# A change to a kernel

A Trainium2 kernel in raw Bass. Each change is traced through the code before it is run; then its result is given, and at the end why.

## The inputs

From the reference program:

~~~python
kernel_name = 'mk_xattn_seq_d4_seqx_r4_80d237'
~~~

The reference program's inputs, by name, type and shape:

~~~text
x: float32 [4, 512, 512]
ctx_2048: float32 [4, 512, 512]
mask_Bx1xSxS2_ff0: float32 [4, 1, 512, 512]
mask_1x1xSxS2_fc1: float32 [1, 1, 512, 512]
mask_Bx1xSxS2_ff1: float32 [4, 1, 512, 512]
L0_xattn_Wq: float32 [512, 512]
L0_xattn_bq: float32 [512]
L0_xattn_Wk: float32 [512, 128]
L0_xattn_bk: float32 [128]
L0_xattn_Wv: float32 [512, 128]
L0_xattn_bv: float32 [128]
L0_xattn_Wo: float32 [512, 512]
L0_xattn_bo: float32 [512]
L0_xattn_gamma: float32 [512]
L0_xattn_beta: float32 [512]
L1_xattn_ln1_s: float32 [512]
L1_xattn_ln1_b: float32 [512]
L1_xattn_w_qkv: float32 [512, 1536]
L1_xattn_b_qkv: float32 [1536]
L1_xattn_w_ao: float32 [512, 512]
L1_xattn_b_ao: float32 [512]
L1_xattn_ln2_s: float32 [512]
L1_xattn_ln2_b: float32 [512]
L1_xattn_w_q: float32 [512, 512]
L1_xattn_b_q: float32 [512]
L1_xattn_w_kv: float32 [512, 1024]
L1_xattn_b_kv: float32 [1024]
L1_xattn_w_co: float32 [512, 512]
L1_xattn_b_co: float32 [512]
L1_xattn_ln3_s: float32 [512]
L1_xattn_ln3_b: float32 [512]
L1_xattn_w1: float32 [512, 2048]
L1_xattn_b1: float32 [2048]
L1_xattn_w2: float32 [2048, 512]
L1_xattn_b2: float32 [512]
L2_xattn_ln1_w: float32 [512]
L2_xattn_ln1_b: float32 [512]
L2_xattn_ln2_w: float32 [512]
L2_xattn_ln2_b: float32 [512]
L2_xattn_maa_x: float32 [512]
L2_xattn_maa_w1: float32 [512, 160]
L2_xattn_maa_w2: float32 [5, 32, 512]
L2_xattn_maa_stack: float32 [1, 5, 512]
L2_xattn_time_decay: float32 [512]
L2_xattn_td_w1: float32 [512, 64]
L2_xattn_td_w2: float32 [64, 512]
L2_xattn_u: float32 [32, 16, 1]
L2_xattn_Wr: float32 [512, 512]
L2_xattn_Wk: float32 [512, 512]
L2_xattn_Wv: float32 [512, 512]
L2_xattn_Wg: float32 [512, 512]
L2_xattn_Wo: float32 [512, 512]
L2_xattn_gn_w: float32 [512]
L2_xattn_gn_b: float32 [512]
L2_xattn_ffn_maa_k: float32 [512]
L2_xattn_ffn_maa_r: float32 [512]
L2_xattn_Wfk: float32 [512, 512]
L2_xattn_Wfr: float32 [512, 512]
L2_xattn_Wfv: float32 [512, 512]
L3_xattn_ln1_w: float32 [512]
L3_xattn_ln1_b: float32 [512]
L3_xattn_ln2_w: float32 [512]
L3_xattn_ln2_b: float32 [512]
L3_xattn_maa_x: float32 [512]
L3_xattn_maa_w1: float32 [512, 160]
L3_xattn_maa_w2: float32 [5, 32, 512]
L3_xattn_maa_stack: float32 [5, 512]
L3_xattn_time_decay: float32 [512]
L3_xattn_decay_w1: float32 [512, 64]
L3_xattn_decay_w2: float32 [64, 512]
L3_xattn_faaaa: float32 [32, 16]
L3_xattn_Wr: float32 [512, 512]
L3_xattn_Wk: float32 [512, 512]
L3_xattn_Wv: float32 [512, 512]
L3_xattn_Wg: float32 [512, 512]
L3_xattn_Wo: float32 [512, 512]
L3_xattn_gn_w: float32 [512]
L3_xattn_gn_b: float32 [512]
L3_xattn_ffn_maa_k: float32 [512]
L3_xattn_ffn_maa_r: float32 [512]
L3_xattn_ffn_Wk: float32 [512, 512]
L3_xattn_ffn_Wr: float32 [512, 512]
L3_xattn_ffn_Wv: float32 [512, 512]
~~~

## The kernel

This version passes the check below. Parts that the changes do not touch are left out, as marked.

~~~python
from contextlib import ExitStack
import concourse.bass as bass
from concourse import mybir
F32 = mybir.dt.float32
F32R = mybir.dt.float32r
ALU = mybir.AluOpType
ACT = mybir.ActivationFunctionType
AX = mybir.AxisListType
P = 128
B, L, H = 4, 512, 512
C = H // P
FFN = 4
WSLOTS = 3
# ... lines 14 to 39 left out
    def reach(self, *label):
        self.count += 1
        assert label not in self.marks, label
        self.marks[label] = self.count
        return self.sem, 1
    def when(self, *label):
        return self.sem, (self.known[label] if self.known is not None else 1)
class Ring:
    def __init__(self, known):
        self.labels, self.known = [], known
    def take(self, *label):
        self.labels.append(label)
        n = len(self.labels) - 1
        return RING0 + n % RING, self.labels[n - RING] if n >= RING else None
    def bank(self, *label):
        return RING0 + (self.known[label] if self.known is not None else 0) % RING
SIGNALS = ['tile_ready', 'scores_ready', 'context_ready', 'mlp_ready', 'vb_ready', 'reduced',
           'act_emptied', 'dve_emptied', 'exp_done', 'act_done', 'scores_taken', 'dve_done', 'inverse_done',
           'pool_done', 'normalised']
LOADS = ['x_in', 'xT_in', 'ctx_in', 'rows_in', 'mask0_in', 'mask1_in', 'mask2_in', 's0_in', 'mixers_in', 'stack0', 'stack1', 'x_stored']
def build(nc, a, known, samples=B):
    base = -(-nc.sbuf_base // 32) * 32
    top = nc.sbuf_usable_end
    def place(name, shape, offset, dt=F32):
        n = 1
        for s in shape[1:]:
            n *= s
        assert base + offset + 4 * n <= top, (name, offset + 4 * n)
        return nc.alloc_sbuf_tensor_at(name, shape, dt, offset=base + offset), offset + -(-4 * n // 32) * 32
    at = 0
    x, at = place('x', [P, C, H], at)
    ctxT, at = place('ctxT', [P, C, L], at)
    wring, at = place('wring', [P, WSLOTS, C * H], at)
    maskA, at = place('maskA', [P, C, L], at)
    maskB, at = place('maskB', [P, C, L], at)
    neg, at = place('neg', [P, C, L], at)
    khi0, _ = place('khi0', [P, L], at - 4 * C * L, F32R)
    klo0, _ = place('klo0', [P, L], at - 4 * (C - 1) * L, F32R)
    cols, at = place('cols', [P, C * len(VECTORS)], at)
    scaled, at = place('scaled', [P, 3 * C], at)
    ident, at = place('ident', [P, P], at)
    ones_block, at = place('ones_block', [P, P], at)
    permute, at = place('permute', [P, P], at)
    centre, at = place('centre', [P, P], at)
    gather, at = place('gather', [P, 4, 32], at)
    stats, at = place('stats', [P, C, 6], at)
    moments, at = place('moments', [P, C, 2], at)
    rstd, at = place('rstd', [P, C], at)
    varep, at = place('varep', [P, C], at)
    minus_half, at = place('minus_half', [P, 32], at)
    top_common = at
    rows, at = place('rows', [P, NROWS, H], at)
    srcT, at = place('srcT', [P, C, L], at)
    v1, at = place('v1', [P, C, H], at)
    v0, _ = place('v0', [P, C, 8, 32], at - 8192)
    oT, at = place('oT', [P, C, L], at)
    probs, at = place('probs', [P, PSLOTS, C, L], at)
    xn, _ = place('xn', [P, C, H], at - 4 * PSLOTS * C * L)
    pT, at = place('pT', [P, 4, C, L], at)
# ... lines 99 to 101 left out
    mlp_w, _ = place('mlp_w', [P, 2, 2, C * H], at, F32R)
    qstack, at = place('qstack', [96, 2, 4, L], at, F32R)
    kstack, at = place('kstack', [96, 2, 4, L], at, F32R)
    split, at = place('split', [P, 2, L], at)
    hi, at = place('hi', [P, 4, L], at, F32R)
    lo, at = place('lo', [P, 4, L], at, F32R)
    row_max, at = place('row_max', [P, PSLOTS, C], at)
    row_sum, at = place('row_sum', [P, PSLOTS, C], at)
    row_inv, at = place('row_inv', [P, PSLOTS, C], at)
    at = top_common
    xa, at = place('xa', [P, C, L + 1], at)
    sx, at = place('sx', [P, C, L], at)
    mix, at = place('mix', [P, 4, C, L], at)
    xn2, _ = place('xn2', [P, C, H], at - 16 * C * L)
    centred, _ = place('centred', [P, C, H], at - 16 * C * L)
    squared, _ = place('squared', [P, C, H], at - 12 * C * L)
    ffn_w, _ = place('ffn_w', [P, 2, 2, C * H], at, F32R)
# ... lines 119 to 125 stand in the diff
    vT, at = place('vT', [P, 2, L], at)
    vhi, at = place('vhi', [P, 2, L], at, F32R)
# ... lines 128 to 140 stand in the diff
    ginv, at = place('ginv', [P, C, 32], at)
    with ExitStack() as stack:
        ps = stack.enter_context(nc.psum_tensor('ps', [P, 8, 512], F32))
        sems = {n: stack.enter_context(nc.semaphore(n)) for n in SIGNALS + LOADS + [f'w{i}' for i in range(WSLOTS)]}
        setup_in = stack.enter_context(nc.semaphore('setup_in'))
        sig = {n: Signal(sems[n], (known or {}).get(n)) for n in SIGNALS}
        ring = Ring((known or {}).get('ring'))
        S = sig
        tile_ready, act_emptied, dve_emptied = S['tile_ready'], S['act_emptied'], S['dve_emptied']
        act_done, dve_done, pool_done = S['act_done'], S['dve_done'], S['pool_done']
# ... lines 151 to 162 left out
        with nc.Block() as block:
            @block.gpsimd
            def _(pool):
                pool.memset(minus_half[:, :], -0.5).then_inc(sems['x_stored'], 16)
# ... lines 167 to 170 left out
        def evac_wait(pe, label):
            if label in (act_emptied.known or {}):
                pe.wait_ge(*act_emptied.when(*label))
            else:
                pe.wait_ge(*dve_emptied.when(*label))
        def take(pe, *label):
            bank, before = ring.take(*label)
            if before is not None:
                evac_wait(pe, before)
            return ps[:, bank, :]
# ... lines 181 to 183 left out
        def w_wait(pe, name):
            n = uses[name]
            pe.wait_ge(sems[f'w{n % WSLOTS}'], 16 * (n // WSLOTS + 1))
        loaded = [WSLOTS]
        def load_weights(sp, upto, freed):
            while loaded[0] <= uses[upto]:
                n = loaded[0]
                sp.wait_ge(*freed(BLOCKS[n - WSLOTS]))
                sp.dma_start(wring[:, n % WSLOTS, :], a['blocks'][n]).then_inc(sems[f'w{n % WSLOTS}'], 16)
                loaded[0] += 1
# ... lines 194 to 210 left out
        def freed(name):
# ... lines 212 to 215 left out
        def act_w(act, name, *first):
# ... lines 217 to 223 left out
            nc.scalar.activation(w_parts(name)[0], weights(name), ACT.Copy).then_inc(*act_done.reach('whi', name))
        def pool_w(pool, name):
            pool.wait_ge(*act_done.when('whi', name))
            high, low = w_parts(name)
            nc.gpsimd.tensor_tensor(low, weights(name), high.bitcast(F32), ALU.subtract).then_inc(*pool_done.reach('wlo', name))
        def parts_wait(pe, name):
            pe.wait_ge(*act_done.when('whi', name))
# ... lines 231 to 233 left out
        def to_T3(pe, tile, name, src, oc, fin, ready=None):
# ... lines 235 to 240 left out
            m.then_inc(*fin)
        def to_N3(pe, tile, name, src, tc, fin=None, ready=None, begins=True, ends=True):
# ... lines 243 to 248 left out
            if fin is not None:
                m.then_inc(*fin)
            return m
        def to_T(pe, tile, w, src, oc, base_=0, fin=None, fcs=range(C), ready=None):
# ... lines 253 to 257 left out
            if C - 1 in fcs:
                m.then_inc(*fin)
        def to_N(pe, tile, w, src, tc, n=H, base_=0, fin=None, ready=None):
# ... lines 261 to 265 left out
            m.then_inc(*fin)
# ... lines 267 to 270 left out
        def dve_normalise(dve, tag, tc, out):
            dve.wait_ge(*pool_done.when('rstd', tag, tc))
            nc.vector.tensor_scalar(out[:, tc, :], x[:, tc, :], moments[:, tc, 0:1], rstd[:, tc:tc + 1],
                                    ALU.subtract, ALU.mult).then_inc(*dve_done.reach('xn', tag, tc))
        def dve_norm(dve, tag, out, before, after=None):
# ... lines 276 to 291 left out
        def pe_turn(pe, tag, src, what, wait, matrix=None):
# ... lines 293 to 299 left out
        def pe_norm_turn(pe, tag, src):
# ... lines 301 to 303 left out
            pe_turn(pe, tag, src, 'lnT', wait)
        def act_norm(act, tag, out, wcol, bcol, shift=0, parts=False):
            for c in range(C):
                act.wait_ge(*tile_ready.when('lnT', tag, c))
                nc.scalar.activation(out[:, c, shift:shift + L], ps[:, ring.bank('lnT', tag, c), :], ACT.Identity,
                                     bias=col(bcol, c), scale=col(wcol, c)).then_inc(*act_emptied.reach('lnT', tag, c))
                if parts:
                    act.wait_ge(*act_emptied.when('lnT', tag, c))
                    nc.scalar.activation(hi[:, c, :], out[:, c, :], ACT.Copy).then_inc(*act_done.reach('srcT_hi', c))
# ... lines 313 to 339 left out
        def pe_k(pe, A, g, fcs=range(C), tile=None, ready=None):
            label = ('k', A.tag) if A.shared else ('k', A.tag, g)
            tile = take(pe, *label) if tile is None else tile
            to_T(pe, tile, weights(A.kblk), A.src, 0 if A.shared else g, base_=A.koff, fcs=fcs, ready=ready,
                 fin=tile_ready.reach(*label) if C - 1 in fcs else None)
            return tile
        def pe_values(pe, A, tiles=range(C)):
            w_wait(pe, A.vblk)
            for tc in tiles:
                to_N(pe, take(pe, 'v', A.tag, tc), weights(A.vblk), A.src, tc, n=A.vcols, base_=A.voff,
                     fin=tile_ready.reach('v', A.tag, tc))
# ... lines 351 to 356 left out
        def pe_attention(pe, A):
# ... lines 358 to 374 left out
            part = None
            for n in range(A.heads + LAG + 1):
# ... lines 377 to 383 left out
                for kc in range(C):
# ... lines 385 to 412 left out
                    if not A.shared and g + 2 < A.groups and kc < 2 and i < 2:
                        part = (pe_q, pe_k)[i](pe, A, g + 2, fcs=(2 * kc, 2 * kc + 1), tile=None if kc == 0 else part)
# ... lines 415 to 427 left out
        def sp_stack(sp, A, g, kinds='qk'):
            t, s = A.tag, sems[f'stack{g % 2}']
# ... lines 430 to 435 left out
            for kind in kinds:
# ... lines 437 to 442 left out
                for part, order in enumerate((0, 1, 0) if kind == 'q' else (0, 0, 1)):
                    r = part * A.hd
                    if A.shared:
                        src = (hi, lo)[order][16 * g:16 * g + 16, 0:4, :] if kind == 'q' else (khi0, klo0)[order][16 * g:16 * g + 16, :]
                        dst = buf[r:r + 16, g % 2, :, :] if kind == 'q' else buf[r:r + 16, g % 2, 0, :]
                        copy(dst, src).then_inc(s, 16)
# ... lines 449 to 452 left out
        def act_split(act, A, kind, g):
# ... lines 454 to 462 left out
            nc.scalar.activation(split[:, s, :], ps[:, ring.bank(*label), :], ACT.Identity, bias=bias,
                                 scale=A.scale if kind == 'q' else 1.0).then_inc(*act_emptied.reach(*label))
            if not A.shared and g >= 2:
                act.wait_ge(sems[f'stack{g % 2}'], stack_total(A, g - 2))
            act.wait_ge(*act_emptied.when(*label))
            nc.scalar.activation(A.parts(kind, g)[0], split[:, s, :], ACT.Copy).then_inc(*act_done.reach(f'{kind}hi', t, g))
        last_split = {}
        def pool_split(pool, A, kind, g):
            t, s = A.tag, 0 if kind == 'q' else 1
            high, low = A.parts(kind, g)
            pool.wait_ge(*act_done.when(f'{kind}hi', t, g))
            nc.gpsimd.tensor_tensor(low, split[:, s, :], high.bitcast(F32), ALU.subtract)\
                .then_inc(*pool_done.reach(f'{kind}lo', t, g))
        def act_attention(act, A):
            t = A.tag
            if t == 1:
                act.wait_ge(sems['stack0'], stack_total(A0, 6))
                act.wait_ge(sems['stack1'], stack_total(A0, 7))
# ... lines 481 to 486 left out
            def empty(m, kc):
# ... lines 488 to 492 left out
                nc.scalar.activation(pT[:, m % 4, kc, :], ps[:, ring.bank('pT', t, m, kc), :], ACT.Copy)\
                    .then_inc(*act_emptied.reach('pT', t, m, kc))
# ... lines 495 to 499 left out
            for n in range(A.heads + LAG + 1):
                g, i = divmod(n, 4)
                m = n - LAG
                if m >= 5 and (m - 1) % 4 == 0 and (not A.shared or (m // 4) % 2 == 0):
# ... lines 504 to 506 left out
                    nc.scalar.activation(oT[:, c, :], ps[:, OBANK, :], ACT.Copy).then_inc(*act_done.reach('context', t, c))
# ... lines 508 to 516 left out
            nc.scalar.activation(oT[:, c, :], ps[:, OBANK, :], ACT.Copy).then_inc(*act_done.reach('context', t, c))
        def dve_values(dve, A, tiles):
            t = A.tag
            if t < 2:
                dve.wait_ge(sems['rows_in'], 16 * (t + 1))
# ... lines 522 to 536 left out
        def dve_attention(dve, A):
# ... lines 538 to 540 left out
            dve.wait_ge(sems['mask%d_in' % t], 16)
# ... lines 542 to 552 left out
            def add_max(n, qc):
                s = n % PSLOTS
                if A.shared:
                    dve.wait_ge(*S['scores_ready'].when(t, n, qc))
                    src, other, fin = ps[:, qc, :], A.mask[:, qc, :], S['scores_taken'].reach(t, n, qc)
                else:
                    dve.wait_ge(*S['scores_taken'].when(t, n, qc))
                    src, other, fin = probs[:, s, qc, :], neg[:, qc, :], dve_done.reach('sm', t, n, qc)
                nc.vector.tensor_tensor_reduce(out=probs[:, s, qc, :], in0=src, in1=other, scale=-1.0, scalar=3.0e38,
                                               op0=ALU.add, op1=ALU.min,
                                               accum_out=row_max[:, s, qc:qc + 1]).then_inc(*fin)
# ... lines 564 to 624 left out
        def pool_neg(pool, A):
            pool.wait_ge(sems[f'mask{A.tag}_in'], 16)
# ... lines 627 to 632 left out
        MIX_ROW = {'k': 0, 'w': 1, 'v': 2, 'r': 3, 'g': 4}
        MIX_AT = {'w': 3, 'k': 0, 'v': 1, 'r': 2, 'g': 3}
        HI_AT = {'xk2': 0, 'xr2': 1, 'gated': 2, 'kk': 2}
        def mix_wait(eng, l, name, c):
            eng.wait_ge(*(dve_done if c == C - 1 and name != 'g' else pool_done).when('mix', l, name, c))
        def pe_rwkv(pe, l):
            pe_norm_turn(pe, f'a{l}', xn2)
            w_wait(pe, f'small_{l}')
            small = weights(f'small_{l}')
            for part, (n0, rows_) in enumerate(((0, 128), (128, 32))):
                tile = take(pe, 'z', l, part)
                for fc in range(C):
                    if part == 0:
                        pe.wait_ge(*dve_done.when('xin', l, fc))
# ... lines 647 to 660 stand in the diff
                    w_wait(pe, f'{name}_{l}')
                tile = take(pe, f'{name}p', l, hg) if tile is None else tile
                to_T(pe, tile, weights(f'{name}_{l}'), mix[:, MIX_AT[name]], hg, fcs=fcs,
                     fin=tile_ready.reach(f'{name}p', l, hg) if C - 1 in fcs else None,
                     ready=(lambda fc: mix_wait(pe, l, name, fc)) if hg == 0 else None)
                return tile
            for name in 'wk':
                for c in range(C):
                    mixing(name, c)
            tile = take(pe, 'td', l)
            for fc in range(C):
                mix_wait(pe, l, 'w', fc)
                m = nc.tensor.matmul(tile[0:64, :], small[:, SMALL_TD1 + fc * 64:SMALL_TD1 + (fc + 1) * 64],
                                     mix[:, MIX_AT['w'], fc, :], start=(fc == 0), stop=(fc == C - 1))
            m.then_inc(*tile_ready.reach('td', l))
            for c in range(C):
                mixing('v', c)
            pe.wait_ge(*act_emptied.when('td', l))
            for c in range(C):
                tile = take(pe, 'decay', l, c)
# ... lines 681 to 688 stand in the diff
                pe.wait_ge(*dve_done.when('ruk', l, hg))
                tile = take(pe, 'bonus', l, hg)
                nc.tensor.matmul(tile, ones_block[:, :], ruk[:, :], start=True, stop=True)\
                    .then_inc(*tile_ready.reach('bonus', l, hg))
            def gate(c, fc, tile):
                if (c, fc) == (0, 0):
                    w_wait(pe, f'g_{l}')
                tile = take(pe, 'gp', l, c) if fc == 0 else tile
                to_T(pe, tile, weights(f'g_{l}'), mix[:, MIX_AT['g']], c, fcs=(fc,),
                     fin=tile_ready.reach('gp', l, c) if fc == C - 1 else None,
                     ready=(lambda fc: mix_wait(pe, l, 'g', fc)) if c == 0 else None)
                return tile
            def reduce(group):
                hg, m = divmod(group, HS // 4)
                if m == 0 and hg > 0:
                    pe.wait_ge(*act_done.when('rec', l, hg - 1))
                pe.wait_ge(*pool_done.when('prod', l, 4 * group + 3))
                for jj in range(4):
                    ins = nc.tensor.matmul(ps[32 * jj:32 * jj + 32, OBANK, :], gather[:, m, :], prod[:, (4 * group + jj) % PRODS, :],
                                           start=(m == 0), stop=False, skip_group_check=True)
                ins.then_inc(*S['reduced'].reach(l, group))
                if m == HS // 4 - 1:
                    pe.wait_ge(*dve_emptied.when('bonus', l, hg))
                    nc.tensor.matmul(ps[:, OBANK, :], permute[:, :], bonus[:, :], start=False, stop=True,
                                     skip_group_check=True).then_inc(*S['context_ready'].reach('rec', l, hg))
            part = None
            lag = WKV_LAG
            for t in range(C * HS + lag):
                hg, j = divmod(t, HS)
                if t < C * HS:
                    if j == 0:
                        pe.wait_ge(*dve_done.when('vlo', l, hg))
                    if t >= 4:
                        pe.wait_ge(*S['scores_taken'].when('kv', l, t - 4))
                    nc.tensor.matmul(ps[:, t % 4, :], pick[:, j * P:(j + 1) * P], vhi[:, hg % 2, :], start=True, stop=False)
                    nc.tensor.matmul(ps[:, t % 4, :], pick[:, j * P:(j + 1) * P], vlo[:, hg % 2, :], start=False, stop=True)\
                        .then_inc(*S['vb_ready'].reach(l, t))
# ... lines 726 to 733 stand in the diff
                        part = gate(j // 4, j % 4, part)
                if t >= lag and (t - lag) % 4 == 3:
                    reduce((t - lag) // 4)
            for tc in range(C):
                pe.wait_ge(*S['scores_taken'].when('kv', l, C * HS - C + tc))
                for c in range(C):
                    if tc == 0:
                        pe.wait_ge(*act_done.when('rec', l, c))
                    m = nc.tensor.matmul(ps[:, tc, c * P:(c + 1) * P], recT[:, c, tc * P:(tc + 1) * P], centre[:, :],
# ... lines 743 to 749 left out
            for tc in range(C):
                to_N3(pe, take(pe, 'wo', l, tc), f'o_{l}', (act_hi[:, 2], act_lo[:, 2]), tc, tile_ready.reach('wo', l, tc),
# ... lines 752 to 765 left out
        def dve_rwkv(dve, l):
            def shift_mix(tag, mixes, then=None):
                def shift(c):
                    dve.wait_ge(*act_emptied.when('lnT', tag, c))
# ... lines 770 to 790 left out
            def mixed(name, chunks=range(C)):
                for c in chunks:
                    dve.wait_ge(*tile_ready.when('mix', l, name, c))
                    if name == 'r':
                        dve.wait_ge(*tile_ready.when('z', l, 1))
                    if name == 'g':
                        dve.wait_ge(*tile_ready.when('td', l))
                    nc.vector.scalar_tensor_tensor(mix[:, MIX_AT[name], c, :], ps[:, ring.bank('mix', l, name, c), :],
                                                   col(f'maa_{name}_{l}', c), sx[:, c, :], ALU.add, ALU.mult)\
                        .then_inc(*dve_emptied.reach('mix', l, name, c))
                    if c == C - 1 and name != 'g':
# ... lines 802 to 808 stand in the diff
                dve.wait_ge(*act_emptied.when('vp', l, hg))
                if hg >= 2:
                    dve.wait_ge(*S['vb_ready'].when(l, HS * (hg - 1) - 1))
                nc.vector.tensor_copy(vhi[:, s, :], vT[:, s, :]).then_inc(*dve_done.reach('vhi', l, hg))
                dve.wait_ge(*dve_done.when('vhi', l, hg))
                nc.vector.tensor_tensor(vlo[:, s, :], vT[:, s, :], vhi[:, s, :].bitcast(F32), ALU.subtract)\
                    .then_inc(*dve_done.reach('vlo', l, hg))
            def receptance_in(hg):
                s = hg % 2
                dve.wait_ge(*act_emptied.when('rp', l, hg))
                dve.wait_ge(*act_emptied.when('kp', l, hg))
# ... lines 820 to 831 left out
            dve.wait_ge(*act_done.when('w', l, C - 1))
            dve.wait_ge(sems['s0_in'], 16)
            n = C * HS
            for t in range(n + 1):
                hg, j = divmod(t, HS)
                if t < n:
# ... lines 838 to 840 left out
                    nc.vector.tensor_tensor(kvp[:, t % 3, :], kT[:, hg % 2, :], ps[:, t % 4, :], ALU.mult)\
                        .then_inc(*S['scores_taken'].reach('kv', l, t))
                if t >= 1:
                    u = t - 1
                    ug, uj = divmod(u, HS)
                    dve.wait_ge(*S['scores_taken'].when('kv', l, u))
                    if u >= 3:
                        dve.wait_ge(*pool_done.when('prod', l, u - 3))
                    nc.vector.tensor_tensor_scan(state[:, u % 3, 1:L + 1], decay[:, ug, :], kvp[:, u % 3, :],
                                                 s0[:, ug, uj:uj + 1], ALU.mult, ALU.add)\
# ... lines 851 to 858 stand in the diff
                    receptance_in(hg + 1)
            def heads(ap):
                return ap.rearrange('p (h j) -> p h j', j=HS)
            def wide(ap):
                return ap.unsqueeze(2).to_broadcast([P, 32, HS])
            for tc in range(C):
                dve.wait_ge(*act_done.when('gsq', l, tc))
# ... lines 866 to 871 left out
            fin = small_step('gvar', *(dve_done.when('gsq', l, tc) for tc in range(C)))
            nc.vector.tensor_scalar(gsq[:, :, :], gsq[:, :, :], 1.0 / HS, 1e-5, ALU.mult, ALU.add).then_inc(*fin)
            fin = small_step('root_inverse', act_done.when('root', l))
            nc.vector.reciprocal(ginv[:, :, :], gsum[:, :, :]).then_inc(*fin)
            fin = small_step('root_other', dve_done.when('root_inverse', l))
            nc.vector.tensor_tensor(ginv[:, :, :], gsq[:, :, :], ginv[:, :, :], ALU.mult).then_inc(*fin)
            fin = small_step('root_twice', dve_done.when('root_other', l))
            nc.vector.tensor_tensor(ginv[:, :, :], ginv[:, :, :], gsum[:, :, :], ALU.add).then_inc(*fin)
            fin = small_step('ginv', dve_done.when('root_twice', l))
            nc.vector.reciprocal(ginv[:, :, :], ginv[:, :, :]).then_inc(*fin)
# ... lines 882 to 885 left out
            def low_part(name, c, place_):
                dve.wait_ge(*act_done.when(name + '_hi', l, c))
# ... lines 888 to 890 left out
            for c in range(C + 1):
                if c < C:
                    dve.wait_ge(*act_emptied.when('gnT', l, c))
                    dve.wait_ge(*act_emptied.when('gp', l, c))
# ... lines 895 to 907 left out
            def add_ffn(tc):
                dve.wait_ge(*act_emptied.when('fr', l, tc))
                dve.wait_ge(*tile_ready.when('fv', l, tc))
                nc.vector.tensor_tensor(recT[:, tc, :], ps[:, ring.bank('fv', l, tc), :], gT[:, tc, :], ALU.mult)\
# ... lines 912 to 915 left out
                dve.wait_ge(*dve_done.when('x', l, tc))
            if l == 2:
                dve_norm(dve, 'a3', xn2, add_ffn)
            else:
                for tc in range(C):
# ... lines 921 to 930 stand in the diff
                act.wait_ge(*tile_ready.when('decay', l, c))
                nc.scalar.activation(decay[:, c, :], ps[:, ring.bank('decay', l, c), :], ACT.Exp, bias=col(f'decay_{l}', c))\
                    .then_inc(*act_emptied.reach('decay', l, c))
            def heads_in(hg, names=('k', 'v', 'r')):
                s = hg % 2
                for name in names:
# ... lines 937 to 941 left out
                    nc.scalar.activation(out[:, s, :], ps[:, ring.bank(f'{name}p', l, hg), :], ACT.Copy)\
                        .then_inc(*act_emptied.reach(f'{name}p', l, hg))
            heads_in(0, 'k')
            for c in range(C):
                act.wait_ge(*act_emptied.when('decay', l, c))
                nc.scalar.activation(decay[:, c, :], decay[:, c, :], ACT.Exp, scale=-1.0).then_inc(*act_done.reach('w', l, c))
            heads_in(0, 'vr')
            act.wait_ge(sems['s0_in'], 16)
            for t in range(C * HS):
# ... lines 951 to 953 left out
                nc.scalar.activation(state[:, t % 3, 0:1], s0[:, hg, j:j + 1], ACT.Copy).then_inc(*act_done.reach('s0', l, t))
                if j in (5, 9, 13) and hg + 1 < C:
                    heads_in(hg + 1, 'kvr'[j // 4 - 1])
                if j == 6 and hg > 0:
                    act.wait_ge(*S['context_ready'].when('rec', l, hg - 1))
                    nc.scalar.activation(recT[:, hg - 1, :], ps[:, OBANK, :], ACT.Copy).then_inc(*act_done.reach('rec', l, hg - 1))
                if hg == C - 1 and j % 4 == 3:
                    c = j // 4
                    act.wait_ge(*tile_ready.when('gp', l, c))
                    nc.scalar.activation(gT[:, c, :], ps[:, ring.bank('gp', l, c), :], ACT.Silu)\
                        .then_inc(*act_emptied.reach('gp', l, c))
            act.wait_ge(*S['context_ready'].when('rec', l, C - 1))
            nc.scalar.activation(recT[:, C - 1, :], ps[:, OBANK, :], ACT.Copy).then_inc(*act_done.reach('rec', l, C - 1))
            def high_part(name, c, place_, ready):
                act.wait_ge(*ready)
                nc.scalar.activation(act_hi[:, HI_AT[name], c, :], mix[:, place_, c, :], ACT.Copy)\
                    .then_inc(*act_done.reach(name + '_hi', l, c))
            act_w(act, f'o_{l}')
            for tc in range(C):
                act.wait_ge(*S['vb_ready'].when('centred', l, tc))
                nc.scalar.activation(squared[:, tc, :], ps[:, tc, :], ACT.Square).then_inc(*act_done.reach('gsq', l, tc))
            act.wait_ge(*dve_done.when('gvar', l))
            nc.scalar.activation(gsum[:, :, :], gsq[:, :, :], ACT.Sqrt).then_inc(*act_done.reach('root', l))
            act_w(act, f'fk_{l}')
            for c in range(C + 1):
                if c < C:
                    act.wait_ge(*tile_ready.when('gnT', l, c))
                    nc.scalar.activation(squared[:, c, :], ps[:, ring.bank('gnT', l, c), :], ACT.Identity,
                                         bias=col(f'gn_b_{l}', c), scale=col(f'gn_w_{l}', c))\
                        .then_inc(*act_emptied.reach('gnT', l, c))
# ... lines 984 to 991 left out
            for c in range(C):
                act.wait_ge(*tile_ready.when('fk', l, c))
                nc.scalar.activation(mix[:, 3, c, :], ps[:, ring.bank('fk', l, c), :], ACT.Relu)\
                    .then_inc(*act_emptied.reach('fk', l, c))
                act.wait_ge(*act_emptied.when('fk', l, c))
                nc.scalar.activation(mix[:, 3, c, :], mix[:, 3, c, :], ACT.Square).then_inc(*act_done.reach('kk', l, c))
                high_part('kk', c, 3, act_done.when('kk', l, c))
            act_w(act, f'fv_{l}')
            for tc in range(C):
                act.wait_ge(*tile_ready.when('fr', l, tc))
                nc.scalar.activation(gT[:, tc, :], ps[:, ring.bank('fr', l, tc), :], ACT.Sigmoid)\
                    .then_inc(*act_emptied.reach('fr', l, tc))
        def pool_rwkv(pool, l):
# ... lines 1005 to 1008 left out
            def add_xa(name, c):
                pool.wait_ge(*dve_emptied.when('mix', l, name, c))
                m = mix[:, MIX_AT[name], c, :]
                nc.gpsimd.tensor_tensor(m, m, xa[:, c, 1:L + 1], ALU.add).then_inc(*pool_done.reach('mix', l, name, c))
# ... lines 1013 to 1015 left out
            for t in range(C * HS):
                hg, j = divmod(t, HS)
                pool.wait_ge(*dve_done.when('scan', l, t))
                pool.wait_ge(*act_done.when('s0', l, t))
# ... lines 1020 to 1032 left out
        def ahead(sp, name, index, clear=True):
            if clear:
                sp.sem_clear(sems[name])
            if name[0] == 'w':
                n = int(name[1])
                sp.dma_start(wring[:, n, :], a['blocks'][n]).then_inc(sems[name], 16)
                return
            src, dst = {'ctx_in': ('ctxT', ctxT), 'mask0_in': ('mask0', maskA), 'xT_in': ('xT', srcT)}[name]
            sp.dma_start(dst[:, :, :], a[src][index].rearrange('(c p) t -> p c t', p=P)).then_inc(sems[name], 16)
        with nc.Block() as block:
            @block.sync
            def _(sp):
                for name in ('w0', 'ctx_in', 'xT_in', 'w1', 'mask0_in', 'w2'):
                    ahead(sp, name, 0, clear=False)
                sp.dma_start(maskB[:, :, :], a['mask1'].rearrange('(c p) t -> p c t', p=P)).then_inc(sems['mask1_in'], 16)
        with nc.Fori(0, samples) as b:
            with nc.Block() as block:
                @block.gpsimd
                def _(pool):
                    for n, s in sems.items():
                        if n not in AHEAD + ['mask1_in', 'x_stored']:
                            nc.gpsimd.sem_clear(s)
            with nc.Block() as block:
                @block.tensor
                def _(pe):
# ... lines 1058 to 1072 left out
                    def down(i):
                        parts_wait(pe, f'down_{i}')
                        src = hidden_hi[:, i % 2], hidden_lo[:, i % 2]
# ... lines 1076 to 1089 left out
                def _(act):
# ... lines 1091 to 1093 left out
                    act.wait_ge(sems['stack0'], stack_total(A1, 2))
                    act.wait_ge(sems['stack1'], stack_total(A1, 3))
# ... lines 1096 to 1102 left out
                    for k, name in enumerate(MLP_ORDER):
                        if name.startswith('up'):
                            i = int(name[-1])
                            for c in range(C):
# ... lines 1107 to 1109 left out
                                nc.scalar.activation(hidden[:, c, :], ps[:, ring.bank('up', i, c), :],
                                                     ACT.Gelu_apprx_tanh, bias=col(f'b1_{i}', c))\
                                    .then_inc(*act_emptied.reach('up', i, c))
                                act.wait_ge(*act_emptied.when('up', i, c))
                                if i >= 2:
                                    act.wait_ge(*S['mlp_ready'].when(f'down_{i - 2}'))
                                nc.scalar.activation(hidden_hi[:, i % 2, c, :], hidden[:, c, :], ACT.Copy)\
                                    .then_inc(*act_done.reach('hidden_hi', i, c))
# ... lines 1118 to 1122 left out
                def _(dve):
# ... lines 1124 to 1135 left out
                    for c in range(C):
                        dve.wait_ge(*act_done.when('srcT_hi', c))
                        nc.vector.tensor_tensor(lo[:, c, :], srcT[:, c, :], hi[:, c, :].bitcast(F32), ALU.subtract)\
                            .then_inc(*dve_done.reach('srcT_lo', c))
                    for i in range(FFN):
                        for c in range(C):
                            dve.wait_ge(*act_done.when('hidden_hi', i, c))
# ... lines 1143 to 1155 left out
                def _(pool):
                    nc.gpsimd.memset(v0[:, :, :, :], 0.0).then_inc(*pool_done.reach('v0', 'clear'))
                    pool_attention(pool, A0)
                    pool.wait_ge(sems['x_in'], 16)
                    pool.wait_ge(sems['rows_in'], 16)
# ... lines 1161 to 1170 left out
                    pool.wait_ge(sems['rows_in'], 32)
# ... lines 1172 to 1181 left out
                    pool.wait_ge(sems['rows_in'], 48)
# ... lines 1183 to 1189 left out
                def _(sp):
                    def load(dst, src, name):
                        sp.dma_start(dst, src).then_inc(sems[name], 16)
                    load(rows[:, 0:4, :], a['rows0'].unsqueeze(0).to_broadcast([P, 4, H]), 'rows_in')
                    sp.wait_ge(sems['x_stored'], 16)
                    sp.sem_clear(sems['x_stored'])
# ... lines 1196 to 1203 left out
                    load_weights(sp, 'v1', freed)
# ... lines 1205 to 1207 left out
                    load_weights(sp, 'o1', freed)
                    sp_stack(sp, A1, 3)
                    load_weights(sp, 'k2', freed)
                    load_weights(sp, 'v2', freed)
                    load(rows[:, 0, :], a['rows1'][NROWS:].to_broadcast([P, H]), 'rows_in')
                    load_weights(sp, 'q2', freed)
# ... lines 1214 to 1216 left out
                    sp_stack(sp, A2, 1, 'q')
                    sp_stack(sp, A2, 2)
                    load_weights(sp, 'o2', freed)
                    sp_stack(sp, A2, 3)
                    load_weights(sp, 'down_3', freed)
# ... lines 1222 to 1229 stand in the diff
                    ahead(sp, 'ctx_in', b + 1)
                    ahead(sp, 'mask0_in', b + 1)
                    sp.wait_ge(*dve_done.when('xr2', 3, C - 1))
                    ahead(sp, 'xT_in', b + 1)
                    for n in (1, 2, 0):
                        sp.wait_ge(*freed(BLOCKS[len(BLOCKS) - WSLOTS + (n - len(BLOCKS)) % WSLOTS]))
                        ahead(sp, f'w{n}', b + 1)
                    fin = dve_done.when('x', 3, C - 1)
                    sp.wait_ge(*fin)
                    sp.dma_start(a['out'][b].rearrange('(c p) t -> p c t', p=P), x[:, :, :]).then_inc(sems['x_stored'], 16)
        with nc.Block() as block:
            @block.sync
            def _(sp):
                for name in AHEAD + ['x_stored']:
                    sp.wait_ge(sems[name], 16)
    out = {n: s.marks for n, s in sig.items()}
    out['ring'] = {label: n for n, label in enumerate(ring.labels)}
# ... lines 1247 to 1253 left out
def _arrays(v):
# ... lines 1255 to 1257 left out
    d = {'x': x, 'xT': more(x.transpose(0, 2, 1)), 'ctx': ctx, 'ctxT': more(ctx.transpose(0, 2, 1)),
         'mask0': more(v['mask_Bx1xSxS2_ff0'].reshape(B, L, L)), 'mask1': v['mask_1x1xSxS2_fc1'].reshape(L, L),
         'mask2': v['mask_Bx1xSxS2_ff1'].reshape(B, L, L)}
    g = lambda n: v['L0_xattn_' + n]
    blk = {'kv0': _block(np.concatenate([g('Wk'), g('Wv'), np.zeros((H, 256), np.float32)], 1)),
           'q0': _block(g('Wq').reshape(H, 8, 4, 16).transpose(0, 2, 1, 3).reshape(H, H)),
           'o0': _block(g('Wo').reshape(4, 2, 4, 16, H).transpose(0, 2, 1, 3, 4).reshape(H, H))}
    vec = {'bq0': g('bq').reshape(8, 4, 16).transpose(1, 0, 2).reshape(H), 'bk0': np.pad(g('bk'), (0, 384))}
    r0 = [np.pad(g('bv'), (0, 384)), g('bo'), g('gamma'), g('beta')]
    g = lambda n: v['L1_xattn_' + n]
    q, k, w = np.split(g('w_qkv'), 3, 1)
    k2, w2 = np.split(g('w_kv'), 2, 1)
    blk |= {'q1': _block(q), 'k1': _block(k), 'v1': _block(w), 'o1': _block(g('w_ao')), 'q2': _block(g('w_q')),
            'k2': _block(k2), 'v2': _block(w2), 'o2': _block(g('w_co'))}
    b, b2 = g('b_qkv'), g('b_kv')
    vec |= {'ln1_s': g('ln1_s'), 'ln1_b': g('ln1_b'), 'bq1': b[:H], 'bk1': b[H:2 * H], 'ln2_s': g('ln2_s'),
            'ln2_b': g('ln2_b'), 'bq2': g('b_q'), 'bk2': b2[:H], 'ln3_s': g('ln3_s'), 'ln3_b': g('ln3_b')}
    r1 = [b[2 * H:], g('b_ao'), b2[H:], g('b_co'), g('b2')]
    for i in range(FFN):
# ... lines 1277 to 1283 stand in the diff
        wf = {c: g(f'Wf{c}') if l == 2 else g(f'ffn_W{c}') for c in 'krv'}
        small = _block(g('maa_w1'))
# ... lines 1286 to 1293 stand in the diff
        ms = g('maa_stack').reshape(5, H)
        vec |= {f'{n}_{l}': g(n) for n in ('ln1_w', 'ln1_b', 'ln2_w', 'ln2_b', 'maa_x', 'gn_w', 'gn_b')}
# ... lines 1296 to 1302 stand in the diff
    d['ident'] = np.eye(P, dtype=np.float32)
    d['ones_block'] = np.kron(np.eye(HEADS), np.ones((HS, HS))).astype(np.float32)
    perm, gather = np.zeros((P, P), np.float32), np.zeros((P, 4, 32), np.float32)
    for h in range(HEADS):
        for j in range(HS):
            m, jj = divmod(j, 4)
# ... lines 1309 to 1312 left out
    d['centre'] = perm.T @ (np.eye(P) - d['ones_block'] / HS)
    return {n: np.ascontiguousarray(w, dtype=np.float32) for n, w in d.items()}
def kernel(**inputs):
    import numpy as np
    import concourse.bacc as bacc
    from concourse.bass_utils import run_bass_kernel_spmd
    arrays = _arrays({n: np.asarray(w) for n, w in inputs.items()})
# ... lines 1320 to 1327 left out
~~~

## The check

Each version is built for the chip and then run in the instruction-level simulator with its race detector on. The run must end, and the outputs must be finite and agree with the reference within bounds. A version can fail by a data race, a semaphore race, a deadlock, NaN or inf, wrong values, a read of memory that it has not written, or a refusal by the build. The simulator fills memory that was never written with NaN and refuses most reads of bytes that still belong to an earlier tile.

## Change 1, to the kernel above

~~~diff
--- before.py
+++ after.py
@@ -119,7 +119,7 @@
     act_hi, _ = place('act_hi', [P, 3, C, L], at + 4 * 4 * C * H, F32R)
     act_lo, _ = place('act_lo', [P, 4, C, L], at - 16 * C * L, F32R)
     decay, at = place('decay', [P, C, L], at)
-    z, at = place('z', [P, 2, L], at)
+    z, at = place('z', [32, 2, L], at)
     tdh, at = place('tdh', [64, L], at)
     kT, at = place('kT', [P, 2, L], at)
     rT, at = place('rT', [P, 2, L], at)
@@ -128,13 +128,16 @@
     vlo, at = place('vlo', [P, 2, L], at, F32R)
     ruk, at = place('ruk', [P, L], at)
     bonus, at = place('bonus', [P, L], at)
+    mixers, over = place('mixers', [96, 5 * H], at)
+    mix_w, over = place('mix_w', [96, 5 * H], over, F32R)
+    zstack, over = place('zstack', [96, 5, L], over, F32R)
     kvp, at = place('kvp', [P, 3, L], at)
     state, at = place('state', [P, 3, L + 1], at)
     prod, at = place('prod', [P, PRODS, L], at)
     recT, at = place('recT', [P, C, L], at)
+    assert over <= at
     gT, at = place('gT', [P, C, L], at)
     pick, at = place('pick', [P, HS * P], at, F32R)
-    mixers, at = place('mixers', [P, 2 * H], at)
     s0, at = place('s0', [P, C, HS], at)
     gsum, at = place('gsum', [P, C, 32], at)
     gsq, at = place('gsq', [P, C, 32], at)
@@ -647,14 +650,14 @@
                     m = nc.tensor.matmul(tile[0:rows_, :], small[:, SMALL_MAA + fc * 160 + n0:SMALL_MAA + fc * 160 + n0 + rows_],
                                          mix[:, 2, fc, :], start=(fc == 0), stop=(fc == C - 1))
                 m.then_inc(*tile_ready.reach('z', l, part))
-            pe.wait_ge(sems['mixers_in'], 16 * (l - 1))
+            pe.wait_ge(*dve_done.when('mix_w', l))
             def mixing(name, c):
                 f = MIX_ROW[name]
-                r, part = (32 * f, 0) if f < 4 else (0, 1)
                 if c == 0:
-                    pe.wait_ge(*act_emptied.when('z', l, part))
+                    pe.wait_ge(*dve_done.when('z_lo', l, name))
+                    pe.wait_ge(*(act_emptied.when('z', l, int(f == 4)) if name in 'rg' else act_done.when('z_hi2', l, name)))
                 tile = take(pe, 'mix', l, name, c)
-                nc.tensor.matmul(tile, mixers[r:r + 32, part * H + c * P:part * H + (c + 1) * P], z[r:r + 32, part, :],
+                nc.tensor.matmul(tile, mix_w[0:96, f * H + c * P:f * H + (c + 1) * P], zstack[0:96, f, :],
                                  start=True, stop=True).then_inc(*tile_ready.reach('mix', l, name, c))
             def project(hg, name, fcs=range(C), tile=None):
                 if hg == 0:
@@ -681,8 +684,9 @@
                 nc.tensor.matmul(tile, small[0:64, SMALL_TD2 + c * P:SMALL_TD2 + (c + 1) * P], tdh[:, :],
                                  start=True, stop=True).then_inc(*tile_ready.reach('decay', l, c))
             project(0, 'k')
-            for c in range(C):
-                mixing('r', c)
+            for name in 'rg':
+                for c in range(C):
+                    mixing(name, c)
             project(0, 'v')
             project(0, 'r')
             def bonus_sum(hg):
@@ -726,8 +730,6 @@
                     if hg + 1 < C and 1 <= j <= 12:
                         fc = (j - 1) % 4
                         part = project(hg + 1, 'kvr'[(j - 1) // 4], (fc,), None if fc == 0 else part)
-                    if hg == 0 and 11 <= j <= 14:
-                        mixing('g', j - 11)
                     if j == 3:
                         bonus_sum(hg)
                     if hg == C - 1:
@@ -802,7 +804,22 @@
                         dve.wait_ge(*dve_emptied.when('mix', l, name, c))
                         m = mix[:, MIX_AT[name], c, :]
                         nc.vector.tensor_tensor(m, m, xa[:, c, 1:L + 1], ALU.add).then_inc(*dve_done.reach('mix', l, name, c))
-            for name in 'wkvr':
+            dve.wait_ge(*act_done.when('mix_w', l))
+            nc.vector.tensor_tensor(mix_w[64:96, :], mixers[64:96, :], mix_w[64:96, :].bitcast(F32), ALU.subtract)\
+                .then_inc(*dve_done.reach('mix_w', l))
+            def z_low(name):
+                dve.wait_ge(*act_done.when('z_hi', l, name))
+                nc.vector.tensor_tensor(zstack[32:64, MIX_ROW[name], :], z[:, 'wkvrg'.index(name) % 2, :],
+                                        zstack[0:32, MIX_ROW[name], :].bitcast(F32), ALU.subtract)\
+                    .then_inc(*dve_done.reach('z_lo', l, name))
+            z_low('w')
+            z_low('k')
+            mixed('w')
+            z_low('v')
+            mixed('k')
+            z_low('r')
+            z_low('g')
+            for name in 'vrg':
                 mixed(name)
             def values_in(hg):
                 s = hg % 2
@@ -851,8 +868,6 @@
                         .then_inc(*dve_done.reach('scan', l, u))
                 if t < n and j == 6:
                     bonus_out(hg)
-                if t < n and hg == 0 and j >= 12:
-                    mixed('g', (j - 12,))
                 if t < n and j == 10 and hg + 1 < C:
                     values_in(hg + 1)
                 if t < n and j == 13 and hg + 1 < C:
@@ -921,10 +936,19 @@
                     add_ffn(tc)
         def act_rwkv(act, l):
             act_norm(act, f'a{l}', xa, f'ln1_w_{l}', f'ln1_b_{l}', shift=1)
-            for part, rows_ in enumerate((128, 32)):
+            act.wait_ge(sems['mixers_in'], 16 * (l - 1))
+            nc.scalar.activation(mix_w[:, :], mixers[:, :], ACT.Copy).then_inc(*act_done.reach('mix_w', l))
+            for k, name in enumerate('wkvrg'):
+                f = MIX_ROW[name]
+                part, row = (0, 32 * f) if f < 4 else (1, 0)
                 act.wait_ge(*tile_ready.when('z', l, part))
-                nc.scalar.activation(z[0:rows_, part, :], ps[0:rows_, ring.bank('z', l, part), :], ACT.Tanh)\
-                    .then_inc(*act_emptied.reach('z', l, part))
+                src = ps[row:row + 32, ring.bank('z', l, part), :]
+                if k >= 2:
+                    act.wait_ge(*dve_done.when('z_lo', l, 'wkvrg'[k - 2]))
+                nc.scalar.activation(z[:, k % 2, :], src, ACT.Tanh).then_inc(*act_done.reach('z', l, name))
+                nc.scalar.activation(zstack[0:32, f, :], src, ACT.Tanh).then_inc(*act_done.reach('z_hi', l, name))
+                fin = act_emptied.reach('z', l, part) if name in 'rg' else act_done.reach('z_hi2', l, name)
+                nc.scalar.activation(zstack[64:96, f, :], src, ACT.Tanh).then_inc(*fin)
             act.wait_ge(*tile_ready.when('td', l))
             nc.scalar.activation(tdh[:, :], ps[0:64, ring.bank('td', l), :], ACT.Tanh).then_inc(*act_emptied.reach('td', l))
             for c in range(C):
@@ -1222,8 +1246,8 @@
                     sp.wait_ge(*dve_done.when('x', 1, C - 1))
                     load(s0[:, :, :], a['ctx'][b, 2:2 + HS, :].rearrange('(c r) (q j) -> (r q) c j', c=C, j=HS), 's0_in')
                     load(mixers[:, :], a['mixers'][0], 'mixers_in')
-                    load_weights(sp, 'fv_2', freed)
-                    sp.wait_ge(*tile_ready.when('mix', 2, 'g', C - 1))
+                    load_weights(sp, 'small_3', freed)
+                    sp.wait_ge(*dve_done.when('x', 2, C - 1))
                     load(mixers[:, :], a['mixers'][1], 'mixers_in')
                     load_weights(sp, 'fv_3', freed)
                     sp.wait_ge(*pool_done.when('prev', 'f3'))
@@ -1277,7 +1301,7 @@
         s = slice(i * H, (i + 1) * H)
         blk |= {f'up_{i}': _block(g('w1')[:, s]), f'down_{i}': _block(g('w2')[s])}
         vec[f'b1_{i}'] = g('b1')[s]
-    mixers = np.zeros((2, P, 2 * H), np.float32)
+    mixers = []
     for l in (2, 3):
         g = lambda n: v[f'L{l}_xattn_' + n]
         td, u = ('td', 'u') if l == 2 else ('decay', 'faaaa')
@@ -1286,8 +1310,7 @@
         small[:, SMALL_TD1:SMALL_TD2] = _block(g(f'{td}_w1'))[:, :SMALL_TD2 - SMALL_TD1]
         small[:64, SMALL_TD2:SMALL_TD2 + H] = g(f'{td}_w2')
         blk[f'small_{l}'] = small
-        mixers[l - 2, :, :H] = g('maa_w2')[:4].reshape(P, H)
-        mixers[l - 2, :32, H:] = g('maa_w2')[4]
+        mixers.append(np.tile(g('maa_w2').transpose(1, 0, 2).reshape(32, 5 * H), (3, 1)))
         for n, w in (('k', g('Wk')), ('r', g('Wr')), ('v', g('Wv')), ('g', g('Wg')), ('o', g('Wo')),
                      ('fk', wf['k']), ('fr', wf['r']), ('fv', wf['v'])):
             blk[f'{n}_{l}'] = _block(w.T)
@@ -1296,7 +1319,7 @@
         vec |= {f'maa_{n}_{l}': ms[i] for i, n in enumerate('kwvrg')}
         vec |= {f'decay_{l}': g('time_decay'), f'u_{l}': g(u).reshape(H), f'ffn_k_{l}': g('ffn_maa_k'),
                 f'ffn_r_{l}': g('ffn_maa_r')}
-    d['mixers'] = mixers
+    d['mixers'] = np.stack(mixers)
     d['blocks'] = np.stack([blk[n] for n in BLOCKS])
     d['cols'] = np.stack([vec[n] for n in VECTORS]).reshape(len(VECTORS), C, P).transpose(2, 0, 1).reshape(P, -1)
     d['rows0'], d['rows1'] = np.stack(r0), np.stack(r1)
~~~

### Trace

**Step 1: the hunks.**
- Placement: `z` becomes 32 partitions. `mixers`, `mix_w` and `zstack` are overlaid from the start of `kvp`, and the old `mixers` is dropped.
- PE mixing: it waits on `mix_w`, `z_lo` and `z_hi2` or `z` emptied. The contraction is now 96 rows.
- PE order: `mixing('g')` moves from the WKV loop to follow `r`.
- DVE: a low part of `mix_w`, five `z_low` calls and a new order of `mixed`. `mixed('g')` leaves the scan loop.
- ACT: a `mix_w` copy and 15 Tanh instructions, with `z` in two slots.
- SP: the second `mixers` load waits on `x,2,C-1` and follows `small_3`.
- Host: `mixers` becomes [2, 96, 2560].

**Step 2: space.** `mixers`, `mix_w` and `zstack` take 10240 bytes each, 30720 in all. Under them lie `kvp` 6144, `state` 6156 padded to 6176, `prod` 2048·PRODS and `recT` 8192. `assert over <= at` needs PRODS of at least 5, whose value is left out. The total shrinks by the old 4096 bytes of `mixers`, so the top limit is not threatened.

**Step 3: overlay against earlier users.** Counting from `decay`, `kvp` starts at 8192+4096+2048+4096·5+2048·2 = 38912. So `mixers` covers 38912 to 49152, inside `act_hi` (32768 to 57344), and `mix_w` covers 49152 to 59392, which takes in `act_hi[2]`. Can the layer 3 load hit live `act_hi` data? It waits on `dve_done.when('x', 2, C - 1)`. Each `x` add follows `tile_ready.when('fv', l, tc)` in `add_ffn`, so the matmuls that read those bytes are complete. The first load waits on `x,1`, the same gate as the `s0` load; the phase 1 layout there is partly left out.

**Step 4: overlay against later users.** ACT writes `state[:, t % 3, 0:1]`; slot 2 begins at 6144+4104 = 10248, inside `mix_w`. Could PE still be reading? Before that loop ACT runs `heads_in(0, 'vr')`, whose tiles PE projects after all `r` and `g` mixing. The Trainium skill's TensorE page says matmuls complete in program order, so those reads are over. PE had waited on `dve_done` `mix_w`, so the DVE read of `mixers` is over too. The overlay holds here.

**Step 5: values and operands.** Host rows are `maa_w2` transposed to (32, 5, H), tiled three times; `MIX_ROW` gives k, w, v, r, g as 0 to 4, the former order. `zstack` holds hi, lo, hi; `mix_w` holds hi, hi, lo after the in-place subtract on rows 64 to 96. The product is zh·wh + zl·wh + zh·wl, which is right. `z_low` has both SBUF inputs starting in quadrant 0, so the two-quadrant hang of the Vector page does not arise. ACT reads 32-row PSUM slices at 0, 32, 64 and 96, all quadrant starts.

**Step 6: ring banks.** What size can the ring have? `kv` uses `ps[:, t % 4, :]`, banks 0 to 3, while `project` takes ring banks in the same loop, and `OBANK` holds the reduction. Of 8 banks at most 3 remain, and even with `OBANK` counted in, at most 4. The RING constant itself is left out, but this bounds it.

PE takes, with n the index of z part 0:
- z0 at n, z1 at n+1.
- mix w0 at n+2, w1 at n+3, w2 at n+4, w3 at n+5.

With RING = 3, w1 needs z0 emptied, and w2 needs `labels[n+4-3]` = z1 emptied. With RING = 4, w2 needs z0 and w3 needs z1. Either way some `w` tile waits on `act_emptied` `('z', l, 1)`.

**Step 7: who empties z.** ACT loops over `wkvrg`:
- k=0 (w), k=1 (k): no `z_lo` wait.
- k=2 (v): waits `z_lo w`.
- k=3 (r): waits `z_lo k`, then marks z0 emptied.
- k=4 (g): waits `dve_done.when('z_lo', l, 'wkvrg'[k - 2])`, which is `z_lo v`, before the Tanh on part 1. Only the last g Tanh reaches `('z', l, 1)`.

So z1 is emptied only after `z_lo v`. The old code emptied z1 with one unconditional Tanh.

**Step 8: when DVE does z_lo v.** DVE order: `z_low('w')`, `z_low('k')`, `mixed('w')`, `z_low('v')`. `mixed('w')` walks c = 0 to 3, each with `dve.wait_ge(*tile_ready.when('mix', l, name, c))`. It needs w2 and w3 finished before `z_low('v')` can issue.

Run with three banks in layer 2:
- PE finishes z0 and z1, and passes `mix_w`, `z_lo w` and `z_hi2 w`. w0 goes into the third bank.
- ACT finishes w, k, v, then r; z0 is emptied. PE issues w1.
- PE takes w2 and waits on z1 emptied.
- ACT at g waits on `z_lo v`.
- DVE consumes w0 and w1, then waits on tile_ready w2.

The cycle is PE (w2) → ACT (g) → DVE (`z_low('v')` behind `mixed('w')`) → PE (w2). With four banks the same cycle closes at w3.

**Step 9: can anything break the cycle?** `take` calls `evac_wait` at once, before the matmul, and `act_emptied` holds the z labels, so the wait is real. Each engine's waits run in program order on its queue. Pool only adds `xa` after `dve_emptied` and increments none of the three semaphores involved. The cycle is independent of timing.

**Step 10: remaining places.** SP loads up to `small_3` and then waits on `x,2`; `small_3` comes after the layer 2 blocks, so no layer 2 weight is held back. In the rows of `z`, ACT reuses slot k%2 after `z_lo` of k-2, closing that WAR. Moving `g` to before the scan is paired on PE and DVE. `mix[MIX_AT['g']]` is 3, as for `w`: DVE's `mixed('g')` waits on `tile_ready.when('td', l)`, which follows PE's last read of w. No second fault is seen.

**Step 11: weighing.** Layout, arithmetic and operand legality hold on the printed lines. The ring wait for z part 1 closes a three-engine cycle in layer 2 on every schedule, for any ring size the eight banks allow. The forecast is a deadlock before any output of the first sample is stored.

Verdict before the run: it deadlocks (chance of passing: 4 in 100).

### Result

The version deadlocked.

~~~text
DeadlockException: Deadlock detected!
simulate(): machine quiescent with 43 timeline(s) still parked — deadlock:
  core 0 I-10868: parked on SemWait { wait: SyncWait { sync_type: semaphore, id: 107, ant_name: Some("dve_emptied"), wait_mode: sem_ge_imm, wait_value: Some(91), wait_reg: None }, receive_overhead_ns: 35 }
  core 0 I-11831: parked on SemWait { wait: SyncWait { sync_type: semaphore, id: 100, ant_name: Some("tile_ready"), wait_mode: sem_ge_imm, wait_value: Some(352), wait_reg: None }, receive_overhead_ns: 0 }
[cut]
~~~

## Trying a fix

Steps 6 to 9 found it. `dve_emptied` 91 is likely Pool's wait behind DVE's `mixed('w')`; DVE's and PE's waits are in the cut part. `z_low('v')` must precede `mixed('w')`, because only DVE's order closes the cycle; ACT's slot wait must stay.

~~~diff
--- before.py
+++ after.py
@@ -815,6 +815,6 @@
             z_low('w')
             z_low('k')
+            z_low('v')
             mixed('w')
-            z_low('v')
             mixed('k')
             z_low('r')
~~~

ACT's Tanh groups for r and g now need only `z_lo` of k and v, and neither needs a mix tile. Both z banks are emptied and PE can take every w tile. No count of instructions, slot or byte changes. The remaining risk is a race or further wait that the deadlock hid: the overlay on phase 1 bytes, or Pool's left-out order for g, now drained before the scan. Chance of passing: 85 in 100.

The patched version passed the check.

The passing run confirms that `z_low('v')` ahead of `mixed('w')` cures the deadlock. It was not run on a chip. "Only DVE's order closes the cycle" is false: the ring take and ACT's wait on `'wkvrg'[k - 2]` close it too. A third slot in `z`, with `k - 3`, would be another place, not run. Given up: DVE starting `mixed('w')` before v's Tanh. Every other hunk stays; none was tested alone.

## Why change 1 failed

The deciding rule comes from the code: `take` waits for the tile one ring earlier, so the release of that tile must not depend on the tile being taken. Before the change, each part of z was emptied by one Tanh that waited only for its `tile_ready`, so no DVE step stood between them. A chip would hang too, because the same semaphore waits are in the program (not run).

The trace in hindsight. The forecast was right, and steps 6 to 8 decided it. These recounts hold: 38912 for the start of `kvp`, 30720 bytes of overlay, PRODS of at least 5, 10248 for `state` slot 2, and w2 or w3 as the tile that blocks. Step 10's claim that `small_3` follows the layer 2 blocks rests on the left-out `BLOCKS`. Steps 2 and 6 say themselves that PRODS and RING are not printed. The failing version was built and simulated, so the overlay assertion already held there; the patched version shows that the overlay and the moved `g` mixing pass the check. Neither run gives the ring size.

To carry over. When the release of a ring tile is made to wait on another engine's new step, count forward one ring length from that tile. Then check that this step does not sit, in its engine's program order, behind a wait for the tile found there or for one that the ring gives out later.
